# A change to a kernel

A Trainium2 kernel in Tile for eight cores. Each change is traced through the code before it is run; then its result is given, and at the end why.

## The inputs

From the reference program:

~~~python
kernel_name = 'mk_decoder_postln_d1_seqx_r8_dc769d'
~~~

The reference program's inputs, by name, type and shape, before any split over the cores:

~~~text
x: bfloat16 [2, 512, 128]
ctx_1024: bfloat16 [2, 32, 128]
L0_attn_ln1_w: bfloat16 [128]
L0_attn_ln1_b: bfloat16 [128]
L0_attn_q_w: bfloat16 [128, 128]
L0_attn_q_b: bfloat16 [128]
L0_attn_k_w: bfloat16 [128, 128]
L0_attn_k_b: bfloat16 [128]
L0_attn_v_w: bfloat16 [128, 128]
L0_attn_v_b: bfloat16 [128]
L0_attn_o_w: bfloat16 [128, 128]
L0_attn_o_b: bfloat16 [128]
L0_attn_ln2_w: bfloat16 [128]
L0_attn_ln2_b: bfloat16 [128]
L0_attn_fc_w: bfloat16 [512, 128]
L0_attn_fc_b: bfloat16 [512]
L0_attn_proj_w: bfloat16 [128, 512]
L0_attn_proj_b: bfloat16 [128]
L0_xattn_Wq: bfloat16 [128, 128]
L0_xattn_bq: bfloat16 [128]
L0_xattn_Wk: bfloat16 [128, 128]
L0_xattn_bk: bfloat16 [128]
L0_xattn_Wv: bfloat16 [128, 128]
L0_xattn_bv: bfloat16 [128]
L0_ffn_w_g: bfloat16 [128, 8]
L0_ffn_c_fc: bfloat16 [8, 128, 512]
L0_ffn_c_proj: bfloat16 [8, 512, 128]
~~~

## The kernel

This version passes the check below.

~~~python
from contextlib import ExitStack
import numpy as np
import ml_dtypes
import concourse.bass as bass
from concourse import mybir
BF = mybir.dt.bfloat16
F32 = mybir.dt.float32
ALU = mybir.AluOpType
ACT = mybir.ActivationFunctionType
AX = mybir.AxisListType
EPS = 1e-5
CAP = 320.0
SCALE = float(1.0 / np.sqrt(128.0))
def input_shard_spec():
    return {
        "x": ("core_a", ("core_b", "hbm"), None),
        "ctx_1024": ("core_a", None, None),
    }
FILL = (11, 3, 1, 5, 0, 0, 0, 0, 0, 0, 0, 0, 5, 8, 5, 6, 1, 16, 5, 9, 4, 5, 0)
RFC, RO, RP, RBK, RBV, RVB, RONE = 0, 4, 5, 6, 7, 8, 32
def _consts():
    bf = ml_dtypes.bfloat16
    p = np.arange(128)
    h, d = p // 8, p % 8
    same_h = h[:, None] == h[None, :]
    picks = np.zeros((128, 2))
    picks[[RVB + 1, RONE], 0] = 1.0
    picks[[RVB + 2, RONE], 1] = 1.0
    first = np.concatenate([np.eye(128), d[:, None] == d[None, :], picks], axis=1)
    collect = np.stack([same_h & (d[None, :] == e) for e in range(8)], axis=1)
    upper = p[:, None] < p[None, :]
    eight = np.broadcast_to(p[:, None] < 8, (128, 128))
    center = np.eye(128) - 1.0 / 128
    second = np.concatenate([same_h, collect.reshape(128, 1024), center, upper, eight], axis=1)
    before = np.zeros((8, 128, 128))
    for r in range(8):
        before[r, :r, :] = 1.0
    as_bf = lambda a: np.ascontiguousarray(a.astype(np.float32).astype(bf))
    return as_bf(first), as_bf(second), as_bf(before.reshape(1024, 128))
def kernel(tc, ins, outs):
    with tc.manual_schedule():
        _body(tc, ins, outs)
def _body(tc, ins, outs):
    nc = tc.nc
    out = outs[0]
    first_np, second_np, before_np = _consts()
    c_first = nc.inline_tensor(first_np, name="c_first")
    c_second = nc.inline_tensor(second_np, name="c_second")
    c_before = nc.inline_tensor(before_np, name="c_before")
    groups = [list(range(8))]
    with (
        tc.sbuf_pool(name="w", bufs=1) as W,
        tc.sbuf_pool(name="s", bufs=1) as S,
        tc.tile_pool(name="ps", bufs=1, space=bass.MemoryType.PSUM) as P,
        ExitStack() as stack,
    ):
        def psum(bank, shape, dt=F32, name=None):
            return P.tile(shape, dt, name=name or f"ps{bank}", tag=f"b{bank}")
        nc.scalar.preload_act_table_set("natural_log_exp_and_others")
        ones = W.tile([128, 128], BF, name="ones")
        nc.vector.memset(ones[:], 1.0)
        junk = [psum(0, [128, 512], name="junk")]
        fill = iter(FILL)
        def warm(width=128):
            for _ in range(next(fill)):
                nc.tensor.matmul(junk[0][:, 512 - width : 512], lhsT=ones[:], rhs=ones[:, 0:1].to_broadcast([128, width]), start=True, stop=True)
        def load(name, shape, src, eng=None, dt=BF):
            t = W.tile(shape, dt, name=name)
            (eng or nc.sync).dma_start(out=t[:], in_=src)
            return t
        qkvb, rows, rows2 = (W.tile([128, 128], BF, name=n) for n in ("qkvb", "rows", "rows2"))
        nc.vector.memset(qkvb[:], 0.0)
        nc.vector.memset(qkvb[RONE : RONE + 1, :], 1.0)
        nc.vector.memset(rows[:], 0.0)
        nc.vector.memset(rows2[:], 0.0)
        def row(tile, i, key):
            nc.sync.dma_start(out=tile[i : i + 1, :], in_=ins[key][None, :])
        col = lambda k: ins[k][:].rearrange("(p o) -> p o", o=1)
        x_sb = load("x_sb", [128, 128], ins["x"][0, :, :])
        wq = load("wq", [128, 128], ins["L0_attn_q_w"][:, :], nc.gpsimd)
        first = load("first", [128, 258], c_first[:, :])
        wv = load("wv", [128, 128], ins["L0_attn_v_w"][:, :])
        ln1 = W.tile([128, 2], BF, name="ln1")
        nc.gpsimd.dma_start(out=ln1[:, 0:1], in_=col("L0_attn_ln1_w"))
        wk = load("wk", [128, 128], ins["L0_attn_k_w"][:, :])
        nc.gpsimd.dma_start(out=ln1[:, 1:2], in_=col("L0_attn_ln1_b"))
        row(qkvb, RVB, "L0_attn_v_b")
        row(qkvb, RVB + 1, "L0_attn_k_b")
        row(qkvb, RVB + 2, "L0_attn_q_b")
        fcw = load("fcw", [128, 4, 128], ins["L0_attn_fc_w"].rearrange("(j f) c -> f j c", j=4))
        second = load("second", [128, 1536], c_second[:, :])
        wo = load("wo", [128, 128], ins["L0_attn_o_w"][:, :])
        prw = load("prw", [128, 4, 128], ins["L0_attn_proj_w"].rearrange("c (j f) -> c j f", j=4))
        row(rows, RO, "L0_attn_o_b")
        nc.sync.dma_start(out=rows[RFC : RFC + 4, :], in_=ins["L0_attn_fc_b"][:].rearrange("(j f) -> j f", j=4))
        ln2 = W.tile([128, 2], BF, name="ln2")
        nc.sync.dma_start(out=ln2[:, 0:1], in_=col("L0_attn_ln2_w"))
        nc.sync.dma_start(out=ln2[:, 1:2], in_=col("L0_attn_ln2_b"))
        row(rows, RP, "L0_attn_proj_b")
        cfc, cpr = [], []
        def load_cfc(i):
            cfc.append(load(f"cfc{i}", [128, 4, 512], ins["L0_ffn_c_fc"][4 * i : 4 * i + 4, :, :].rearrange("e d f -> d e f")))
        load_cfc(0)
        ctx = load("ctx", [32, 128], ins["ctx_1024"][0, :, :])
        xwq = load("xwq", [128, 128], ins["L0_xattn_Wq"][:, :])
        xwk = load("xwk", [128, 128], ins["L0_xattn_Wk"][:, :])
        row(rows2, RBK, "L0_xattn_bk")
        row(rows2, RBV, "L0_xattn_bv")
        bq = load("bq", [128, 1], col("L0_xattn_bq"))
        load_cfc(1)
        xwv = load("xwv", [128, 128], ins["L0_xattn_Wv"][:, :])
        wg = load("wg", [128, 8], ins["L0_ffn_w_g"][:, :])
        pid = nc.sync.partition_id()
        before = load("before", [128, 128], c_before[bass.ds(pid * 128, 128), :])
        for i in range(8):
            cpr.append(load(f"cpr{i}", [128, 4, 128], ins["L0_ffn_c_proj"][i, :, :].rearrange("(j f) c -> f j c", j=4)))
        ident, dmat = first[:, 0:128], first[:, 128:256]
        same_h = second[:, 0:128]
        collect = second[:, 128:1152].rearrange("p (e j) -> p e j", e=8)
        center, upper, eight = second[:, 1152:1280], second[:, 1280:1408], second[:, 1408:1536]
        st = W.tile([128, 9], F32, name="st")
        nc.vector.memset(st[:, 6:8], 0.0)
        nc.vector.memset(st[:, 8:9], 128.0 * EPS)
        mhalf = W.tile([128, 1], F32, name="mhalf")
        nc.vector.memset(mhalf[:], -0.5)
        pexp = W.tile([128, 128], BF, name="pexp")
        nc.vector.memset(pexp[:], 0.0)
        vx = W.tile([128, 128], BF, name="vx")
        nc.vector.memset(vx[:], 0.0)
        allc = W.tile([128, 16], BF, name="allc")
        nc.vector.memset(allc[:], 0.0)
        def pick(i, n=128):
            return ident[:, i : i + 1].to_broadcast([128, n])
        def pick1(i):
            return first[:, 256 + i : 257 + i].to_broadcast([128, 128])
        def mm(out, lhsT, rhs, start=False, stop=False, **kw):
            nc.tensor.matmul(out, lhsT=lhsT, rhs=rhs, start=start, stop=stop, **kw)
        def stats(src, name, on_pool=False):
            nc.vector.bn_stats(out=st[:, 0:6], in_=src)
            mv = S.tile([128, 2], F32, name=name + "_mv")
            nc.vector.bn_aggr(out=mv[:], in_=st[:])
            rs = S.tile([128, 1], F32, name=name + "_rs")
            if on_pool:
                nc.gpsimd.tensor_tensor(out=rs[:], in0=mv[:, 1:2], in1=mhalf[:], op=ALU.pow)
            else:
                ln = S.tile([128, 1], F32, name=name + "_ln")
                nc.scalar.activation(out=ln[:], in_=mv[:, 1:2], func=ACT.Ln)
                nc.scalar.activation(out=rs[:], in_=ln[:], func=ACT.Exp, scale=-0.5)
            return mv, rs
        def centered(src, mv, name):
            xc = S.tile([128, 128], F32, name=name)
            nc.vector.tensor_scalar(out=xc[:], in0=src, scalar1=mv[:, 0:1], scalar2=None, op0=ALU.subtract)
            return xc
        def scaled(xc, rs, name, dt=BF):
            o = S.tile([128, 128], dt, name=name)
            nc.vector.tensor_scalar(out=o[:], in0=xc[:], scalar1=rs[:, 0:1], scalar2=None, op0=ALU.mult)
            return o
        every = W.tile([128, 1024], BF, name="every")
        cc = stack.enter_context(tc.collective(replica_groups=groups, shared_outs=[allc[:], every[:]], sems=2))
        warm(256)
        warm()
        spread = W.tile([128, 8, 128], BF, name="spread")
        nc.gpsimd.tensor_copy(
            spread[:].rearrange("p e (h d) -> p e h d", d=8),
            ident.rearrange("p (h e o) -> p e h o", e=8, o=1).to_broadcast([128, 8, 16, 8]),
        )
        mv1, rs1 = stats(x_sb[:], "ln1")
        xc1 = centered(x_sb[:], mv1, "xc1")
        xn = scaled(xc1, rs1, "xn")
        wtp = psum(6, [128, 3, 128], BF)
        wT = W.tile([128, 3, 128], BF, name="wT")
        nc.tensor.transpose(wtp[:, 0, :], wv[:], ident)
        nc.tensor.transpose(wtp[:, 2, :], wq[:], ident)
        nc.tensor.transpose(wtp[:, 1, :], wk[:], ident)
        nc.scalar.copy(wT[:], wtp[:])
        warm()
        tp = psum(1, [128, 128], BF)
        nc.tensor.transpose(tp[:], xn[:], ident)
        xnT = S.tile([128, 128], BF, name="xnT")
        nc.vector.tensor_scalar(out=xnT[:], in0=tp[:], scalar1=ln1[:, 0:1], scalar2=ln1[:, 1:2], op0=ALU.mult, op1=ALU.add)
        v_ps, ka, kb, qa, qb = psum(2, [128, 128]), psum(3, [128, 128]), psum(6, [128, 128]), psum(7, [128, 128]), psum(1, [128, 128])
        warm()
        mm(v_ps[:], qkvb[:], pick(RVB), start=True)
        mm(v_ps[:], wT[:, 0, :], xnT[:], stop=True)
        def project(out, j, bias):
            mm(out[:], wT[:, j, :], xnT[:], start=True)
            mm(out[:], qkvb[:], bias, stop=True)
        project(ka, 1, pick(RVB + 1))
        project(kb, 1, pick1(0))
        vT = S.tile([128, 128], BF, name="vT")
        nc.vector.tensor_copy(vT[:], v_ps[:])
        vr = [psum(4, [128, 4, 128]), psum(5, [128, 4, 128])]
        warm()
        for e in range(4):
            mm(vr[0][:, e, :], spread[:, e, :], vT[:], start=True, stop=True)
        project(qa, 2, pick(RVB + 2))
        for e in range(4, 8):
            mm(vr[1][:, e - 4, :], spread[:, e, :], vT[:], start=True, stop=True)
        project(qb, 2, pick1(1))
        def feature(ya, yb, name):
            ex = S.tile([128, 128], F32, name=name + "_ex")
            nc.scalar.activation(out=ex[:], in_=ya[:], func=ACT.Exp)
            f = S.tile([128, 1, 128], BF, name=name)
            nc.vector.scalar_tensor_tensor(out=f[:, 0, :], in0=ex[:], scalar=1.0, in1=yb[:], op0=ALU.min, op1=ALU.max)
            return f
        def product(out, a, f, n):
            nc.vector.tensor_tensor(out=out, in0=a, in1=f[:].to_broadcast([128, n, 128]), op=ALU.mult)
        fk = feature(ka, kb, "fk")
        pr = S.tile([128, 8, 128], BF, name="pr")
        product(pr[:, 0:4, :], vr[0][:], fk, 4)
        ks = psum(2, [128, 128])
        warm()
        mm(ks[:], dmat, fk[:, 0, :], start=True, stop=True)
        fq = feature(qa, qb, "fq")
        vs = S.tile([128, 4, 128], BF, name="vs")
        nc.scalar.copy(vs[:], vr[1][:])
        kv0, kv1, kv2 = psum(3, [128, 4, 128]), psum(6, [128, 2, 128]), psum(7, [128, 2, 128])
        ftp = psum(0, [128, 4, 128], BF)
        for j in range(4):
            nc.tensor.transpose(ftp[:, j, :], fcw[:, j, :], ident)
        warm()
        mm(kv0[:], dmat, pr[:, 0:4, :], start=True, stop=True)
        product(pr[:, 4:8, :], vs[:], fk, 4)
        fcT = W.tile([128, 4, 128], BF, name="fcT")
        nc.scalar.copy(fcT[:], ftp[:])
        wtp2 = psum(4, [128, 2, 128], BF)
        nc.tensor.transpose(wtp2[:, 0, :], wo[:], ident)
        warm()
        mm(kv1[:], dmat, pr[:, 4:6, :], start=True, stop=True)
        mm(kv2[:], dmat, pr[:, 6:8, :], start=True, stop=True)
        rd = S.tile([128, 128], BF, name="rd")
        nc.vector.tensor_tensor(out=rd[:], in0=ks[:], in1=fq[:, 0, :], op=ALU.mult)
        kvs = S.tile([128, 2, 128], BF, name="kvs")
        nc.scalar.copy(kvs[:], kv1[:])
        rr = S.tile([128, 8, 128], BF, name="rr")
        product(rr[:, 0:4, :], kv0[:], fq, 4)
        den = psum(1, [128, 128])
        warm()
        mm(den[:], same_h, rd[:], start=True, stop=True)
        lden = S.tile([128, 128], F32, name="lden")
        nc.scalar.activation(out=lden[:], in_=den[:], func=ACT.Ln)
        rden = S.tile([128, 128], F32, name="rden")
        nc.scalar.activation(out=rden[:], in_=lden[:], func=ACT.Exp, scale=-1.0)
        product(rr[:, 6:8, :], kv2[:], fq, 2)
        product(rr[:, 4:6, :], kvs[:], fq, 2)
        woT = W.tile([128, 128], BF, name="woT")
        nc.scalar.copy(woT[:], wtp2[:, 0, :])
        ptp = psum(5, [128, 4, 128], BF)
        for j in range(4):
            nc.tensor.transpose(ptp[:, j, :], prw[:, j, :], ident)
        prT = W.tile([128, 4, 128], BF, name="prT")
        nc.scalar.copy(prT[:], ptp[:])
        at = psum(2, [128, 128])
        warm()
        for e in (0, 1, 2, 3):
            mm(at[:], collect[:, e, :], rr[:, e, :], start=(e == 0))
        x1, y1, y1T = psum(3, [128, 128]), psum(6, [128, 128]), psum(7, [128, 128])
        mm(x1[:], ident, x_sb[:], start=True)
        mm(x1[:], pick(RO), rows[:])
        warm()
        for e in (6, 7, 4, 5):
            mm(at[:], collect[:, e, :], rr[:, e, :], stop=(e == 5))
        for acc, l, r in ((y1, ident, x_sb[:]), (y1T, x_sb[:], ident)):
            mm(acc[:], l, r, start=True)
            mm(acc[:], l, r)
        atT = S.tile([128, 128], BF, name="atT")
        nc.vector.tensor_tensor(out=atT[:], in0=at[:], in1=rden[:], op=ALU.mult)
        hp = psum(1, [128, 4, 128])
        for j in range(4):
            mm(hp[:, j, :], rows[:], pick(RFC + j), start=(j == 0), skip_group_check=True)
        warm()
        mm(x1[:], atT[:], woT[:], stop=True)
        mm(y1[:], atT[:], woT[:])
        mm(y1T[:], woT[:], atT[:])
        mv2, rs2 = stats(x1[:], "ln2")
        nc.scalar.preload_act_table_set("gelu_and_others")
        xc2 = centered(x1[:], mv2, "xc2")
        for i in (RO, RP):
            mm(y1[:], pick(i), rows[:])
            mm(y1T[:], rows[:], pick(i))
        ctp = psum(4, [128, 32], BF)
        nc.tensor.transpose(ctp[:], ctx[:], ident[0:32, 0:32])
        ctxT = W.tile([128, 32], BF, name="ctxT")
        nc.vector.tensor_copy(ctxT[:], ctp[:])
        side = psum(5, [128, 512], name="side")
        mm(side[:, 0:128], xwq[:], center, start=True, stop=True)
        xn2 = scaled(xc2, rs2, "xn2")
        wqc = W.tile([128, 128], BF, name="wqc")
        nc.vector.tensor_copy(wqc[:], side[:, 0:128])
        junk[0] = psum(0, [128, 512], name="junk")
        warm()
        tp2 = psum(2, [128, 128], BF)
        nc.tensor.transpose(tp2[:], xn2[:], ident)
        xn2T = S.tile([128, 128], BF, name="xn2T")
        nc.vector.tensor_scalar(out=xn2T[:], in0=tp2[:], scalar1=ln2[:, 0:1], scalar2=ln2[:, 1:2], op0=ALU.mult, op1=ALU.add)
        warm()
        for j in range(4):
            mm(hp[:, j, :], fcT[:, j, :], xn2T[:], stop=(j == 3), skip_group_check=True)
        hT = S.tile([128, 4, 128], BF, name="hT")
        nc.scalar.activation(out=hT[:], in_=hp[:], func=ACT.Gelu)
        nc.scalar.preload_act_table_set("natural_log_exp_and_others")
        mm(side[:, 128:160], xwk[:], ctxT[:], start=True)
        mm(side[:, 128:160], rows2[:], pick(RBK, 32), stop=True)
        kT = W.tile([128, 32], BF, name="kT")
        nc.vector.tensor_copy(kT[:], side[:, 128:160])
        warm()
        mm(side[:, 160:192], wqc[:], kT[:], start=True, stop=True)
        mm(side[:, 192:224], bq[:].to_broadcast([128, 128]), kT[:], start=True, stop=True)
        gm = W.tile([128, 32], BF, name="gm")
        brep = W.tile([128, 32], F32, name="brep")
        nc.vector.tensor_scalar(out=gm[:], in0=side[:, 160:192], scalar1=SCALE, scalar2=None, op0=ALU.mult)
        nc.vector.tensor_scalar(out=brep[:], in0=side[:, 192:224], scalar1=SCALE, scalar2=None, op0=ALU.mult)
        warm()
        for j in range(4):
            mm(y1[:], hT[:, j, :], prT[:, j, :], stop=(j == 3))
        for j in range(4):
            mm(y1T[:], prT[:, j, :], hT[:, j, :], stop=(j == 3))
        mva, rsa = stats(y1[:], "lna", on_pool=True)
        y1Ts = S.tile([128, 128], BF, name="y1Ts")
        nc.vector.tensor_copy(y1Ts[:], y1T[:])
        mm(side[0:32, 224:352], ctxT[:], xwv[:], start=True)
        mm(side[0:32, 224:352], pick(RBV, 32), rows2[:], stop=True)
        mm(side[:, 352:360], ones[:], wg[:], start=True, stop=True)
        warm()
        sc = psum(2, [128, 32])
        mm(sc[:], y1Ts[:], gm[:], start=True, stop=True)
        nsg = W.tile([128, 8], F32, name="nsg")
        nc.scalar.copy(vx[0:32, :], side[0:32, 224:352])
        nc.scalar.mul(nsg[:], side[:, 352:360], -1.0)
        sb = S.tile([128, 32], F32, name="sb")
        nc.vector.scalar_tensor_tensor(out=sb[:], in0=sc[:], scalar=rsa[:, 0:1], in1=brep[:], op0=ALU.mult, op1=ALU.add)
        nmx = S.tile([128, 1], F32, name="nmx")
        nc.vector.tensor_reduce(out=nmx[:], in_=sb[:], axis=AX.X, op=ALU.max, negate=True)
        z = S.tile([128, 128], F32, name="z")
        nc.vector.tensor_scalar(out=z[:], in0=y1[:], scalar1=mva[:, 0:1], scalar2=rsa[:, 0:1], op0=ALU.subtract, op1=ALU.mult)
        ssum = S.tile([128, 1], F32, name="ssum")
        nc.scalar.activation(out=pexp[:, 0:32], in_=sb[:], func=ACT.Exp, bias=nmx[:], accum_out=ssum[:])
        rsum = S.tile([128, 1], F32, name="rsum")
        nc.vector.reciprocal(rsum[:], ssum[:])
        warm()
        tpb = psum(2, [128, 128], BF)
        nc.tensor.transpose(tpb[:], pexp[:], ident)
        pT = S.tile([128, 128], BF, name="pT")
        nc.vector.tensor_copy(pT[:], tpb[:])
        av = psum(4, [128, 128])
        warm()
        mm(av[:], pT[:], vx[:], start=True, stop=True)
        y2 = S.tile([128, 128], F32, name="y2")
        nc.vector.scalar_tensor_tensor(out=y2[:], in0=av[:], scalar=rsum[:, 0:1], in1=z[:], op0=ALU.mult, op1=ALU.add)
        y2b = S.tile([128, 128], BF, name="y2b")
        nc.scalar.copy(y2b[:], y2[:])
        mvb, rsb = stats(y2[:], "lnb")
        nc.scalar.preload_act_table_set("gelu_and_others")
        yc = centered(y2[:], mvb, "yc")
        warm()
        tpr = psum(7, [128, 128], BF)
        nc.tensor.transpose(tpr[:], y2b[:], ident)
        y2T = S.tile([128, 128], BF, name="y2T")
        nc.vector.tensor_copy(y2T[:], tpr[:])
        lg = psum(7, [128, 8])
        warm()
        mm(lg[:], y2T[:], wg[:], start=True, stop=True)
        ub = scaled(yc, rsb, "ub")
        lgs = S.tile([128, 1, 8], F32, name="lgs")
        nc.vector.scalar_tensor_tensor(out=lgs[:, 0, :], in0=nsg[:], scalar=mvb[:, 0:1], in1=lg[:], op0=ALU.mult, op1=ALU.add)
        tpu = psum(2, [128, 128], BF)
        warm()
        nc.tensor.transpose(tpu[:], ub[:], ident)
        m8 = S.tile([128, 8, 1], F32, name="m8")
        nc.vector.max(out=m8[:, :, 0], in_=lgs[:, 0, :])
        uT = S.tile([128, 128], BF, name="uT")
        nc.vector.tensor_copy(uT[:], tpu[:])
        msk = S.tile([128, 2, 8], BF, name="msk")
        nc.vector.tensor_tensor(out=msk[:], in0=lgs[:].to_broadcast([128, 2, 8]), in1=m8[:, 0:2, :].to_broadcast([128, 2, 8]), op=ALU.is_equal)
        mskf = msk[:].rearrange("p a b -> p (a b)")
        dl = S.tile([128, 1], F32, name="dl")
        nc.vector.tensor_scalar(out=dl[:], in0=m8[:, 0, :], scalar1=m8[:, 1, :], scalar2=rsb[:, 0:1], op0=ALU.subtract, op1=ALU.mult)
        th = S.tile([128, 1], F32, name="th")
        nc.scalar.activation(out=th[:], in_=dl[:], func=ACT.Tanh, scale=0.5)
        h2 = [None] * 8
        def up(e):
            t = psum((4, 5, 6)[e % 3], [128, 4, 128])
            for j in range(4):
                mm(t[:, j, :], cfc[e // 4][:, e % 4, 128 * j : 128 * j + 128], uT[:], start=True, stop=True)
            h2[e] = S.tile([128, 4, 128], BF, name=f"h2_{e}")
            nc.scalar.activation(out=h2[e][:], in_=t[:], func=ACT.Gelu)
        ye = [None] * 8
        def down(e):
            ye[e] = psum((1, 2, 7, 0)[e % 4], [128, 128])
            for j in range(4):
                mm(ye[e][:], h2[e][:, j, :], cpr[e][:, j, :], start=(j == 0), stop=(j == 3))
        warm()
        up(0)
        cnt = psum(7, [128, 16])
        mm(cnt[:], ones[:], mskf, start=True, stop=True)
        cnts = S.tile([1, 16], BF, name="cnts")
        nc.vector.tensor_copy(cnts[:], cnt[0:1, :])
        inc = cc.remote_dma_broadcast_einops(allc[0:8, :], cnts[:], remote_sem=cc.sems[0], repeat="R p f -> S (R p) f")
        cc.wait_inc(cc.sems[0], inc, acquire=[allc[:]])
        rk = psum(3, [128, 16])
        mm(rk[:], upper, mskf, start=True)
        up(1)
        u = scaled(yc, rsb, "u", F32)
        pp = S.tile([128, 2, 1], F32, name="pp")
        nc.vector.tensor_scalar(out=pp[:, 0, :], in0=th[:], scalar1=0.5, scalar2=0.5, op0=ALU.mult, op1=ALU.add)
        nc.vector.tensor_scalar(out=pp[:, 1, :], in0=th[:], scalar1=-0.5, scalar2=0.5, op0=ALU.mult, op1=ALU.add)
        wp = S.tile([128, 2, 8], F32, name="wp")
        nc.vector.tensor_tensor(out=wp[:], in0=msk[:], in1=pp[:].to_broadcast([128, 2, 8]), op=ALU.mult)
        acc = [u, None]
        def combine(e):
            nacc = S.tile([128, 128], F32, name=f"acc{e}")
            prev = acc[e % len(acc)]
            if prev is None:
                nc.vector.tensor_scalar(out=nacc[:], in0=ye[e][:], scalar1=we[:, e : e + 1], scalar2=None, op0=ALU.mult)
            else:
                nc.vector.scalar_tensor_tensor(out=nacc[:], in0=ye[e][:], scalar=we[:, e : e + 1], in1=prev[:], op0=ALU.mult, op1=ALU.add)
            acc[e % len(acc)] = nacc
        up(2)
        down(0)
        mm(rk[:], before[:], allc[:])
        mm(rk[:, 8:16], eight, allc[:, 0:8], stop=True)
        up(3)
        down(1)
        wkp = S.tile([128, 16], F32, name="wkp")
        nc.vector.scalar_tensor_tensor(out=wkp[:], in0=rk[:], scalar=CAP, in1=wp[:].rearrange("p a b -> p (a b)"), op0=ALU.is_lt, op1=ALU.mult)
        we = S.tile([128, 8], F32, name="we")
        nc.vector.tensor_tensor(out=we[:], in0=wkp[:, 0:8], in1=wkp[:, 8:16], op=ALU.add)
        up(4)
        down(2)
        up(5)
        combine(0)
        combine(1)
        down(3)
        up(6)
        combine(2)
        down(4)
        up(7)
        nc.scalar.preload_act_table_set("natural_log_exp_and_others")
        combine(3)
        down(5)
        combine(4)
        down(6)
        combine(5)
        both = S.tile([128, 128], F32, name="both")
        nc.vector.tensor_tensor(out=both[:], in0=acc[0][:], in1=acc[1][:], op=ALU.add)
        acc = [both]
        down(7)
        combine(6)
        combine(7)
        acc = acc[0]
        mvc, rsc = stats(acc[:], "lnc")
        ac = centered(acc[:], mvc, "ac")
        fin = scaled(ac, rsc, "fin")
        inc = cc.remote_dma_broadcast_einops(every[:], fin[:], remote_sem=cc.sems[1], repeat="R (a b) f -> S (R a) (b f)", sizes=dict(b=8))
        cc.wait_inc(cc.sems[1], inc, acquire=[every[:]])
        nc.sync.dma_start(out=out.rearrange("b (p k) c -> (b p) (k c)", k=8), in_=every[:])
~~~

## The check

Each version is built for the chip and then run in the instruction-level simulator with its race detector on. The run must end, and the outputs must be finite and agree with the reference within bounds. A version can fail by a data race, a semaphore race, a deadlock, NaN or inf, wrong values, a read of memory that it has not written, or a refusal by the build. The simulator fills memory that was never written with NaN and refuses most reads of bytes that still belong to an earlier tile. Tile gives a tile its slot at its first write; tiles of one tag take their slots in the order in which the code first writes them, while other ready work may be reordered; a deadlock over slots is found when the kernel is built.

## Change 1, to the kernel above

~~~diff
--- before.py
+++ after.py
@@ -3,6 +3,8 @@
 import ml_dtypes
 import concourse.bass as bass
 from concourse import mybir
+from concourse.kernels.custom_comms.operand import DstId, remote_transfer
+from concourse.libnrt import PhysicalAddress, get_dma_mask_from_physical, logical_to_physical_core_id
 BF = mybir.dt.bfloat16
 F32 = mybir.dt.float32
 ALU = mybir.AluOpType
@@ -28,7 +30,8 @@
     picks[[RVB + 2, RONE], 1] = 1.0
     first = np.concatenate([np.eye(128), d[:, None] == d[None, :], picks], axis=1)
     collect = np.stack([same_h & (d[None, :] == e) for e in range(8)], axis=1)
-    upper = p[:, None] < p[None, :]
+    token = 8 * (p % 16) + p // 16
+    upper = token[:, None] < token[None, :]
     eight = np.broadcast_to(p[:, None] < 8, (128, 128))
     center = np.eye(128) - 1.0 / 128
     second = np.concatenate([same_h, collect.reshape(128, 1024), center, upper, eight], axis=1)
@@ -37,6 +40,9 @@
         before[r, :r, :] = 1.0
     as_bf = lambda a: np.ascontiguousarray(a.astype(np.float32).astype(bf))
     return as_bf(first), as_bf(second), as_bf(before.reshape(1024, 128))
+def _route(root, phys, node):
+    to = logical_to_physical_core_id(root, node, trn_type="TRN2")
+    return PhysicalAddress.from_phys(to), get_dma_mask_from_physical(phys, to)
 def kernel(tc, ins, outs):
     with tc.manual_schedule():
         _body(tc, ins, outs)
@@ -76,7 +82,8 @@
         def row(tile, i, key):
             nc.sync.dma_start(out=tile[i : i + 1, :], in_=ins[key][None, :])
         col = lambda k: ins[k][:].rearrange("(p o) -> p o", o=1)
-        x_sb = load("x_sb", [128, 128], ins["x"][0, :, :])
+        x_sb = W.tile([128, 128], BF, name="x_sb")
+        nc.sync.dma_start(out=x_sb[:], in_=ins["x"][0, :, :].rearrange("(a b) f -> b a f", b=8))
         wq = load("wq", [128, 128], ins["L0_attn_q_w"][:, :], nc.gpsimd)
         first = load("first", [128, 258], c_first[:, :])
         wv = load("wv", [128, 128], ins["L0_attn_v_w"][:, :])
@@ -451,6 +458,25 @@
         mvc, rsc = stats(acc[:], "lnc")
         ac = centered(acc[:], mvc, "ac")
         fin = scaled(ac, rsc, "fin")
-        inc = cc.remote_dma_broadcast_einops(every[:], fin[:], remote_sem=cc.sems[1], repeat="R (a b) f -> S (R a) (b f)", sizes=dict(b=8))
-        cc.wait_inc(cc.sems[1], inc, acquire=[every[:]])
+        for arm in tc.SwitchCoreId([mybir.EngineType.Pool], n=256):
+            rank = arm.logical % 8
+            root, mask = _route(arm.logical - rank, arm.pa.phys, arm.node_id_4)
+            engines = [e for e in range(16) if mask >> e & 1]
+            share = len(engines) // 8
+            cc.remote_dma_fused(
+                [
+                    remote_transfer(
+                        dst_ids=[DstId(rid=root.rid, pnc=root.pnc)],
+                        dma_engine_mask=sum(1 << e for e in engines[b * share : (b + 1) * share]),
+                        remote_sem=cc.sems[1].sem,
+                        src=fin[16 * b : 16 * b + 16, :],
+                        dst=every[16 * rank : 16 * rank + 16, 128 * b : 128 * b + 128],
+                    )
+                    for b in range(8)
+                ]
+            )
+            if rank == 0:
+                base = arm.logical
+                sent = sum(_route(base, logical_to_physical_core_id(base + r, arm.node_id_4, trn_type="TRN2"), arm.node_id_4)[1].bit_count() for r in range(8))
+                cc.wait_inc(cc.sems[1], sent, acquire=[every[:]])
         nc.sync.dma_start(out=out.rearrange("b (p k) c -> (b p) (k c)", k=8), in_=every[:])
~~~

### Trace

1. The hunks in order:
 - Imports: `DstId`, `remote_transfer`, `PhysicalAddress`, `get_dma_mask_from_physical`, `logical_to_physical_core_id`.
 - `_consts`: `upper` is built from `token = 8 * (p % 16) + p // 16`.
 - `_route`: new host-side helper giving the root's address and an engine mask.
 - `x_sb`: same tile, loaded from `"(a b) f -> b a f"`, b=8, a source of shape [8,16,128] into [128,128].
 - Tail: the broadcast of `fin` and the unconditional wait on `cc.sems[1]` give way to a Pool switch over core ids. Each arm sends eight [16,128] slices to the root, and only `rank == 0` waits. The last output DMA is unchanged.

2. The load. Source element (b, a, f) is token 8a+b. Flattened into 128 partitions it lands at p = 16b+a. First: p=0 is token 0 and p=1 is token 8. Middle: p=67 has b=4, a=3, so token 28. Last: p=127 has b=7, a=15, so token 127. The constant gives 8*(67%16)+67//16 = 24+4 = 28, so it agrees. Element counts are 16,384 on both sides. Are the unequal ranks legal? The SBUF side steps whole partitions only in dim 0, as the Trainium skill's DMA page asks. The three-dim side is DRAM, where stepping is free. The slowest dims are 128 and 8, so k falls to 8 engines, which affects speed only. Whether the builder demands equal shapes is not printed, so this stays a small residual.

3. Does anything else depend on token order? `y1T` uses `x_sb[:]` as lhsT with `ident`, so columns carry the same permutation as rows. `mm(ks[:], dmat, fk...)` contracts over feature partitions and leaves token columns alone. Cross attention uses `ctx`, which is not permuted, and a softmax along 32 context columns per row. `cnt` sums all tokens with `ones`, which is order free.

4. Capacity ranks. `mm(rk[:], upper, mskf, start=True)` computes, for row j, the sum over i of upper[i,j]*msk[i]. With `token[i] < token[j]` this counts earlier tokens in true order. `before` adds rows of earlier cores. `eight` adds first-choice totals to columns 8:16; `allc[0:8]` holds the counts. Nothing else in the capacity ranks indexes tokens by partition, so the question closes on the new `upper` line. It stays bf16 0/1 inside `second`, with width 1536 unchanged.

5. The gather's layout. Old form: `(a b) f -> (R a) (b f)` with token 8a+b at row 16R+a, column 128b+f. New form: `src=fin[16 * b : 16 * b + 16, :]` has partition 16b+a, which is token 8a+b. `dst=every[16 * rank : 16 * rank + 16, 128 * b : 128 * b + 128]` puts it at row 16R+a, column 128b+f. Rank 0, b=0 writes rows 0:16, columns 0:128. Rank 3, b=4 writes rows 48:64, columns 512:640. Rank 7, b=7 writes rows 112:128, columns 896:1024. The 64 slices are disjoint and cover `every` fully on the root. The final rearrange with k=8 reads row p as tokens 8p..8p+7, which matches.

6. Dtypes and lifetime. `fin` is the default BF in `scaled`, and `every` is BF. No cast occurs. `fin` has its own name in a bufs=1 pool and no later writer, so sends in flight cannot be overwritten.

7. The semaphore count. The root waits for `sent`, the sum of `bit_count()` over the eight routes. A sender splits `engines` with `share = len(engines) // 8`. With 16 engines share is 2 and eight transfers use 2 each, giving 16. With 8 engines share is 1, giving 8. Both equal the mask's bit count if each participating engine adds one, the completion counting the Trainium skill's DMA page describes for a core's own DMAs. A mask that is not a multiple of 8 would leave engines unused and the wait unreachable. The masks come from an unseen function, so no verdict rests on that. The sender's `arm.pa.phys` and the root's `logical_to_physical_core_id(base + r, ...)` name the same cores, so both sides use one route. Only the final total is waited for, so partial arrivals cannot release it.

8. The root's order. The wait names `acquire=[every[:]]` within the Pool arm, and the output DMA on SP is traced after the switch and reads `every[:]`. The dependency passes through the acquired tile. No stray increment of `sems[1]` exists: the count exchange uses `sems[0]`. Is there a semaphore race? One waiter, one final total, so none shows.

9. The other ranks. In the passing code `remote_dma_broadcast_einops(every[:], ...)` delivered to all eight cores, and each waited. Now every transfer has `dst_ids=[DstId(rid=root.rid, pnc=root.pnc)]`, with `root` made from `arm.logical - rank`. Take rank 3: its arm sends eight slices to rank 0 and has no wait. Who writes rank 3's own `every`? The tile is created by `every = W.tile([128, 1024], BF, name="every")`. Unlike `allc`, it receives no memset. The only other mention is `shared_outs`. The `dst=every[...]` of rank 3 names rank 0's bytes through `dst_ids`. So no byte of rank 3's `every` is ever written.

10. Is rank 3's read guarded? The line `nc.sync.dma_start(out=out.rearrange(...), in_=every[:])` stands outside the loop over arms and outside `if rank == 0`. Ranks 1 to 7 therefore copy 128 x 1024 never-written elements into their own `out`. The simulator fills such memory with NaN, and the check names a read of unwritten memory as a failure. No printed line says that only rank 0's output counts. If the comparison takes just the root and tolerates that DMA read, the version stands, because steps 2 to 8 close.

11. Other races at the tail. Remote writes touch only the root's `every`, whose reader waits. On ranks 1 to 7 no write meets the read, so there is no race there. PSUM and tags are unchanged. No DMA transpose exists beside the remote writes, so the crossbar hazard does not arise.

12. Weighing. The permutation, rank mask, gather layout and root count agree. The certain fact is step 10: seven cores read an `every` that nobody writes. This occurs on every schedule. It should surface as an unwritten read, or as NaN in those cores' outputs. The main uncertainty is whether only the root's output is judged, followed by the engine masks and the unequal-rank load. The forecast is failure by a read of never-written memory.

Verdict before the run: it reads memory that it has not written, or goes out of bounds (chance of passing: 45 in 100).

### Result

The version read memory that it had not written, or went out of bounds.

~~~text
concourse.bass_interp.WorkerFailure: Worker process crashed during simulation: 2 (exit code 1), 3 (exit code 1), 4 (exit code 1), 5 (exit code 1), 6 (exit code 1), 7 (exit code 1), 8 (exit code 1)
Worker 2 raised RuntimeError: Attempt to read data for sbuf tensor every_195 (id: 43) accessed memory that's uninitialized
(The other workers' errors are in this exception's `raised`, and on stderr.)
~~~

## Trying a fix

Step 10 found it: workers 2 to 8 fit ranks 1 to 7, whose `every` (`every_195`) receives no slice, yet the store outside the arms reads it. The store belongs under `rank == 0`, issued by Pool, the switch's only engine; this keeps the gather to the root.

~~~diff
--- before.py
+++ after.py
@@ -480,3 +480,3 @@
                 sent = sum(_route(base, logical_to_physical_core_id(base + r, arm.node_id_4, trn_type="TRN2"), arm.node_id_4)[1].bit_count() for r in range(8))
                 cc.wait_inc(cc.sems[1], sent, acquire=[every[:]])
-        nc.sync.dma_start(out=out.rearrange("b (p k) c -> (b p) (k c)", k=8), in_=every[:])
+                nc.gpsimd.dma_start(out=out.rearrange("b (p k) c -> (b p) (k c)", k=8), in_=every[:])
~~~

Only the root now reads `every`, inside the arm that announces `sent`, so the store waits for all 64 slices. Ranks 1 to 7 leave `out` unwritten, which fails if the check compares every core's output. The engine masks behind `sent` and the store from Pool inside an arm are smaller risks. The use of a single root suggests that its output is the one compared. Chance of passing: 66 in 100.

The patched version passed the check.

The run confirms that the store was the only read at fault, and that the check needs no written `out` on ranks 1 to 7; it was not run on a chip. The patch cures the fault and keeps the gather to one root. It gives up any store on the other cores and moves the root's from the SP queue to Pool. Sending every slice to all eight cores, with the count announced on each, would also fill the seven tiles, but would take the gather back.

## Why change 1 failed

The rule is the check's own refusal of reads of memory that was never written, and the code shows no writer on seven cores. Before the change, the broadcast filled the tile on every core, and each core's store waited for it.

On a chip the root's result does not depend on what the other cores read. Those cores would store whatever SBUF held, into outputs that carry no result. Only the checker objects (not run on a chip).

The trace in hindsight. The forecast was right, and by the real cause. Steps 9 and 10 decided it: the destination is the root alone, and the output DMA stands outside the switch.

Step 9 is false in "The only other mention is `shared_outs`". The tile also stands in `acquire=[every[:]]`, in `dst=every[...]` and in the output DMA. None of these writes a non-root core's own bytes, so the conclusion holds.

Recounted: 64 disjoint slices, token 28 at partition 67, and k of 8 all stand.

The patched version's pass settles for the simulator the unequal-rank load, the masks and `sent`. It also settles step 10's doubt: the check passes although seven cores store nothing. Step 7's engine masks rested on an unseen function, and its one increment per engine on a page about a core's own DMAs.

To carry over. When a broadcast becomes a gather to one root, list for each non-root core every later read of the destination tile, especially reads after the per-core switch. For each, name the write, local or remote, that fills that core's own tile, or confine the read to the root.
